# A change to a kernel

A Trainium2 kernel in raw Bass. Each change is traced through the code before it is run; then its result is given, and at the end why.

## The inputs

From the reference program:

~~~python
kernel_name = 'mk_gnn_resnorm_d2_gnn_r8_24be26'
~~~

The reference program's inputs, by name, type and shape:

~~~text
x: float32 [12500, 64]
src: int32 [212500]
dst: int32 [212500]
edge_attr_16: float32 [212500, 16]
L0_gnn_W1: float32 [144, 64]
L0_gnn_b1: float32 [64]
L0_gnn_W2: float32 [144, 64]
L0_gnn_b2: float32 [64]
L0_gnn_W3: float32 [144, 64]
L0_gnn_b3: float32 [64]
L1_gnn_W_edge: float32 [2, 64, 16]
L1_gnn_b_edge: float32 [2, 64]
L1_gnn_W_pre: float32 [2, 64, 192]
L1_gnn_b_pre: float32 [2, 64]
L1_gnn_W_post: float32 [2, 64, 1024]
L1_gnn_b_post: float32 [2, 64]
L1_gnn_W_lin: float32 [2, 64, 64]
L1_gnn_b_lin: float32 [2, 64]
L1_gnn_bn_gamma: float32 [2, 64]
L1_gnn_bn_beta: float32 [2, 64]
~~~

## The kernel

This version passes the check below. Parts that the changes do not touch are left out, as marked.

~~~python
from contextlib import ExitStack
import numpy as np
import concourse.bass as bass
from concourse import mybir
F32 = mybir.dt.float32
I32 = mybir.dt.int32
I16 = mybir.dt.int16
BF16 = mybir.dt.bfloat16
ALU = mybir.AluOpType
ACT = mybir.ActivationFunctionType
AX_X = mybir.AxisListType.X
N, E, D, FE = 12500, 212500, 64, 16
P = 128
G = 8
H = 2
J = G // H
GE = G * P
SLOTS = 4
NG = -(-E // (GE * SLOTS)) * SLOTS
EP = NG * GE
CH = 512
NCH = -(-N // CH)
# ... lines 23 to 28 stand in the diff
EPS_STD = 1e-5
EPS_BN = 1e-5
AVG_LOG = float(np.log(17.0))
LAYERS = 2
def gate(eng):
    eng.nop(nofuse=True)
class Chip:
# ... lines 36 to 38 left out
    def scope(self, ctx):
# ... lines 40 to 42 left out
        sb = lambda name, shape, dt=F32: ctx.enter_context(nc.sbuf_tensor(name + tag, shape, dt))
        ps = lambda name, shape, dt=F32: ctx.enter_context(nc.psum_tensor(name + tag, shape, dt))
        sems = []
        def sem(name):
            sems.append(nc.alloc_semaphore(name + tag))
            return sems[-1]
# ... lines 49 to 53 left out
        return sb, ps, sem
def prepare(chip, dst_pad, flags):
    nc = chip.nc
    with ExitStack() as ctx:
        sb, ps, sem = chip.scope(ctx)
# ... lines 59 to 62 left out
        rows = sb("rows", [1, 2, NG], I32)
# ... lines 64 to 76 left out
        block = ctx.enter_context(nc.Block())
# ... lines 78 to 81 left out
        def _(sp):
            heads = dst_pad[1:1 + EP].rearrange("(a g e) -> a g e", a=1, e=GE)
            sp.dma_start(rows[:, 0, :], heads[:, :, 0], allow_slow_non_contiguous=True).then_inc(s_rows, 16)
            sp.dma_start(rows[:, 1, :], heads[:, :, GE - 1], allow_slow_non_contiguous=True).then_inc(s_rows, 16)
# ... lines 86 to 94 left out
        def _(pool):
            pool.iota(chip.ramp[:, :], [[1, P]], base=0, channel_multiplier=0,
                      allow_small_or_imprecise_dtypes=True)
            pool.iota(chip.shifts[:, :], [[-P, NP // P]], base=0, channel_multiplier=0,
                      allow_small_or_imprecise_dtypes=True)
            pool.memset(chip.ident[:, :], 0.0).then_inc(s_zero, 1)
            pool.wait_ge(s_zero, 1)
            pool.affine_select(out=chip.ident[:, :], in_=chip.ident[:, :], compare_op=ALU.not_equal,
                               fill=1.0, base=0, pattern=[[-1, P]], channel_multiplier=1).then_inc(s_pool, 1)
        @block.vector
# ... lines 105 to 110 stand in the diff
            v.memset(wf[:, 0, 0:1], 1.0)
            v.memset(wf[:, 5, 0:1], 0.0)
            v.tensor_copy(wf[:, 5, 1:], rows[:, 1, :])
            v.tensor_scalar(wf[:, 0, 1:], rows[:, 1, :], 1.0, None, ALU.add).then_inc(s_v, 1)
            v.memset(wf[:, 1, :], 1.0).then_inc(s_v, 1)
            v.wait_ge(s_v, 4)
            v.tensor_tensor_scan(wf[:, 2, :], wf[:, 1, :], wf[:, 5, :], 0.0, ALU.mult, ALU.add).then_inc(s_v, 1)
            v.wait_ge(s_v, 5)
            v.tensor_tensor(wf[:, 3, :], wf[:, 2, :], wf[:, 5, :], ALU.subtract).then_inc(s_v, 1)
            v.tensor_copy(chip.regs[:, 0, :], wf[:, 0, :])
            v.memset(chip.regs[:, 2, 0:1], N)
            v.tensor_copy(chip.regs[:, 2, 1:], rows[:, 0, :])
            v.memset(ones[:, :], 1.0)
            v.tensor_copy(wf[:, 4, 1:], rows[:, 0, :]).then_inc(s_row, 1)
# ... lines 125 to 127 left out
            flat = lambda t: t[:, 1:, :].rearrange("p g j -> p (g j)")
# ... lines 129 to 132 left out
            v.tensor_tensor(chip.dst[:, 1:, :], groups(cur),
                            p_first[:, 0:NG].unsqueeze(2).broadcast_to([P, NG, G]), ALU.subtract).then_inc(s_v, 1)
            v.wait_ge(s_v, 9)
            v.scalar_tensor_tensor(out=flat(chip.last), in0=flat(chip.dst), scalar=1.0, in1=change[:, :],
                                   op0=ALU.add, op1=ALU.mult).then_inc(s_v, 1)
            v.wait_ge(s_v, 10)
            v.tensor_scalar(flat(chip.last), flat(chip.last), -1.0, None, ALU.add).then_inc(s_v, 1)
            v.wait_ge(s_v, 11)
            v.memset(rows[:, 1, 0:1], 0).then_inc(s_free, 1)
# ... lines 142 to 144 left out
            v.tensor_scalar(start[:, :], change[:, :], RESET, None, ALU.mult).then_inc(s_v, 1)
        @block.tensor
        def _(pe):
            pe.wait_ge(s_row, 1)
            pe.matmul(p_first[:, 0:NG], ones[:, :], wf[:, 4, 1:], start=True, stop=True).then_inc(s_first, 1)
def edge_views(src_pad, g):
    return src_pad[bass.ds(g * GE, GE)].rearrange("(h p j) -> p h j", h=H, p=P)
def build_hot(chip, v, hot, table, entry, beyond=None):
    for j in range(G):
        column = table[:, bass.ds(entry, 1), j]
        if beyond is None:
            ins = v.tensor_scalar(hot[:, j, :], chip.ramp[:, :], column, None, ALU.is_equal)
        else:
            ins = v.tensor_scalar(hot[:, j, :], chip.ramp[:, :], column, chip.shifts[:, bass.ds(beyond, 1)],
                                  ALU.subtract, ALU.is_equal)
    return ins
def load_entry(chip, eng, row, entry, low, high):
    return eng.value_load(chip.regs[0:1, row, bass.ds(entry, 1)], min_val=low, max_val=high)
def further_windows(chip, eng, entry, body):
    windows = load_entry(chip, eng, 0, entry, 1, NP // P)
    with eng.If(windows > 1):
# ... lines 166 to 172 stand in the diff
    with ExitStack() as ctx:
        sb, ps, sem = chip.scope(ctx)
        idx = sb("idx", [P, SLOTS, G], I32)
        data = sb("data", [P, SLOTS, G, KC])
# ... lines 177 to 183 stand in the diff
        s_ready = sem("s_ready")
        s_hot = sem("s_hot")
        s_part = sem("s_part")
        s_added = sem("s_added")
        s_hot_x = sem("s_hot_x")
# ... lines 189 to 196 stand in the diff
                    sp.wait_ge(s_hot, g + 1)
                    sp.dma_start(idx[:, r, :].rearrange("p (h j) -> p h j", h=H),
                                 edge_views(src_pad, g)).then_inc(s_idx[r], 16)
                    if first:
                        for h in range(H):
# ... lines 202 to 207 stand in the diff
                for r in range(SLOTS):
                    pool.wait_ge(s_idx[r], k * 16 + 16)
                    gate(pool)
                    for j in range(G):
                        pool.indirect_dma_start(
# ... lines 213 to 218 stand in the diff
                for j in range(G):
# ... lines 220 to 225 stand in the diff
                    g = k * SLOTS + r
                    pe.wait_ge(s_row[r], k * 16 * G + 16 * G)
                    if first:
                        pe.wait_ge(s_ea[r], k * 16 * H + 16 * H)
                    pe.wait_ge(s_hot, g + 3)
                    pe.wait_ge(s_added, g + SLOTS - 1)
                    gate(pe)
                    products(part[:, r % 2], r).then_inc(s_part, 1)
                    def more(n, x):
                        pe.wait_ge(s_hot_x, x)
                        pe.wait_ge(s_added_x, x)
# ... lines 237 to 242 stand in the diff
                at = v.snap((base + n * P).with_bounds(min_val=0, max_val=NP - P))
                return v.tensor_tensor(acc[0:M, bass.ds(at, P)], acc[0:M, bass.ds(at, P)], sums[0:M, 0:P], ALU.add)
            def finish(k, r, g):
                base = load_entry(chip, v, 2, g + 1, 0, N)
                v.wait_ge(s_part, g + 1)
                v.wait_ge(s_added, g + SLOTS)
                add(base, 0, part[:, r % 2]).then_inc(s_added, 1)
                def more(n, x):
                    if_ready = g + SLOTS + 1
                    v.wait_ge(s_added, if_ready)
                    build_hot(chip, v, hot[:, r % 2], chip.dst, g + 1, n).then_inc(s_hot_x, 1)
                    v.wait_ge(s_part_x, x)
                    add(base, n, part_x).then_inc(s_added_x, 1)
                    v.wait_ge(s_added_x, x + 1)
                further_windows(chip, v, g + 1, more)
            v.memset(scratch[:, 1:2], 0.0).then_inc(s_hot, 2)
# ... lines 259 to 264 stand in the diff
                g = k * SLOTS + r
# ... lines 266 to 276 stand in the diff
    pairs = (NCH - start) // 2
    def turn(t):
        for lag, body in stages:
            if 0 <= t - lag < NCH:
                body(t - lag, (t - lag) % 2, (t - lag) // 2)
    for t in range(start):
        turn(t)
    with eng.Fori(0, pairs) as k:
        for t in (start, start + 1):
            for lag, body in stages:
                c = t - lag
                body(k * 2 + c, c % 2, k + c // 2)
    for t in range(start + 2 * pairs, NCH + deep):
        turn(t)
def reused(eng, sem, c):
    if not isinstance(c, int):
        eng.wait_ge(sem, c - 1)
    elif c >= 2:
        eng.wait_ge(sem, c - 1)
def stored(eng, sem, c, n):
    if not isinstance(c, int) or c >= 2:
        eng.wait_ge(sem, n * 16)
def spread(row, c, parts):
    return row[bass.ds(c * CH, CH)].rearrange("(a n) -> a n", a=1).broadcast_to([parts, CH])
def final_count(i):
    return 16 * ((NCH + 1 - i) // 2)
def rows_of(t, c):
    return t[bass.ds(c * CH, CH), :].rearrange("(b p) f -> p b f", p=P)
def degree_rows(chip, rows):
    nc = chip.nc
    R = NP // P
    with ExitStack() as ctx:
        sb, ps, sem = chip.scope(ctx)
        d = sb("d", [P, 7, R])
        one = sb("one", [P, 1])
        s_cnt = sem("s_cnt")
        s_in = sem("s_in")
# ... lines 314 to 316 left out
        s_out = sem("s_out")
        block = ctx.enter_context(nc.Block())
        view = lambda n: rows[n].rearrange("(p r) -> p r", p=P)
        @block.sync
        def _(sp):
            sp.dma_start(rows[0].rearrange("(a n) -> a n", a=1), chip.acc[KC - 1:KC, :]).then_inc(s_cnt, 16)
            sp.wait_ge(s_cnt, 16)
            sp.dma_start(d[:, 0, :], view(0)).then_inc(s_in, 16)
            sp.wait_ge(s_rows, 4)
            for n in range(1, 5):
                sp.dma_start(view(n), d[:, n, :]).then_inc(s_out, 16)
            sp.wait_ge(s_out, 64)
        @block.scalar
        def _(act):
            act.wait_ge(s_deg, 2)
            nc.scalar.activation(d[:, 6, :], d[:, 5, :], ACT.Ln, bias=one[:, 0:1]).then_inc(s_log, 1)
        @block.vector
        def _(v):
            v.memset(one[:, :], 1.0).then_inc(s_deg, 1)
            v.wait_ge(s_in, 16)
# ... lines 337 to 339 left out
            v.reciprocal(d[:, 1, :], d[:, 5, :]).then_inc(s_rows, 1)
            v.wait_ge(s_log, 1)
            v.wait_ge(s_rows, 2)
            v.reciprocal(d[:, 3, :], d[:, 6, :]).then_inc(s_deg, 1)
# ... lines 344 to 439 stand in the diff
    PIECES = 4
    W = R // PIECES
    with ExitStack() as ctx:
        sb, ps, sem = chip.scope(ctx)
        a = sb("a", [P, PIECES, W, D])
        b = sb("b", [P, PIECES, W, D])
        sq = sb("sq", [P, W, D])
        mean = sb("mean", [P, PIECES, W])
        var = sb("var", [P, PIECES, W])
        eps = sb("eps", [P, 1])
        s_a = [sem(f"s_a{n}") for n in range(PIECES)]
        s_v = sem("s_v")
        s_sd = sem("s_sd")
        s_var = sem("s_var")
        s_norm = sem("s_norm")
        s_out = sem("s_out")
        block = ctx.enter_context(nc.Block())
        view = lambda t: t.rearrange("(p q w) f -> q p (w f)", p=P, w=W)
        flat = lambda t, n: t[:, n].rearrange("p w f -> p (w f)")
        @block.sync
        def _(sp):
            for n in range(PIECES):
                sp.dma_start(flat(a, n), view(a_rows)[n]).then_inc(s_a[n], 16)
                sp.dma_start(flat(b, n), view(b_rows)[n]).then_inc(s_a[n], 16)
            for n in range(PIECES):
                sp.wait_ge(s_norm, n + 1)
                sp.dma_start(view(out_rows)[n], flat(b, n)).then_inc(s_out, 16)
            sp.wait_ge(s_out, 16 * PIECES)
        @block.scalar
        def _(act):
            for n in range(PIECES):
                act.wait_ge(s_var, n + 1)
                nc.scalar.activation(var[:, n, :], var[:, n, :], ACT.Sqrt, bias=eps[:, 0:1],
                                     scale=1.0 / D).then_inc(s_sd, 1)
        @block.vector
        def _(v):
            steps = [0]
            def then(ins):
                steps[0] += 1
                ins.then_inc(s_v, 1)
                v.wait_ge(s_v, steps[0])
            then(v.memset(eps[:, :], EPS_LN))
            def finish(n):
                v.wait_ge(s_sd, n + 1)
                then(v.reciprocal(var[:, n, :], var[:, n, :]))
                r3 = var[:, n, :].unsqueeze(2).broadcast_to([P, W, D])
                v.tensor_tensor(b[:, n], a[:, n], r3, ALU.mult).then_inc(s_norm, 1)
            for n in range(PIECES):
                v.wait_ge(s_a[n], 32)
                then(v.tensor_tensor(a[:, n], a[:, n], b[:, n], ALU.add))
                then(v.tensor_reduce(mean[:, n, :], a[:, n], AX_X, ALU.add))
                then(v.tensor_scalar(mean[:, n, :], mean[:, n, :], 1.0 / D, None, ALU.mult))
                m3 = mean[:, n, :].unsqueeze(2).broadcast_to([P, W, D])
                then(v.tensor_tensor(a[:, n], a[:, n], m3, ALU.subtract))
                then(v.tensor_tensor(sq[:, :, :], a[:, n], a[:, n], ALU.mult))
                v.tensor_reduce(var[:, n, :], sq[:, :, :], AX_X, ALU.add).then_inc(s_var, 1)
                if n:
                    finish(n - 1)
            finish(PIECES - 1)
class PnaWeights:
    def __init__(self, sb):
        self.edge = sb("w_edge_feat", [FE, D])
# ... lines 502 to 511 left out
def pna_weights(chip, w, layer, We, be, Wp, bp, Wo, bo, Wl, bl, bn_g, bn_b):
    nc = chip.nc
    AGG = 5 * D
    with ExitStack() as ctx:
        sb, ps, sem = chip.scope(ctx)
# ... lines 517 to 525 left out
        s_w = sem("s_w")
# ... lines 527 to 530 left out
        block = ctx.enter_context(nc.Block())
        col = lambda t: t[layer].rearrange("(f a) -> f a", a=1)
        @block.sync
        def _(sp):
            blocks = lambda t: t.rearrange("f (b c) -> f b c", c=D)
# ... lines 536 to 542 left out
            for to, of in loads:
                sp.dma_start(to, of).then_inc(s_w, 16)
            sp.wait_ge(s_w, 16 * len(loads))
# ... lines 546 to 549 left out
        low, high, both = slice(0, D), slice(D, P), slice(0, P)
        @block.tensor
        def _(pe):
            pe.wait_ge(s_w, 16 * 18)
            for n, (t, at, m) in enumerate(cuts):
                last = pe.transpose(turned(n, slice(0, m)), t[:, at:at + m], chip.ident[0:D, 0:D])
            last.then_inc(s_t, 1)
            pe.wait_ge(s_embed, 1)
            pe.matmul(p_e[0:FE, 0:D], we[:, :], embed[:, 0:D], start=True, stop=True)
            pe.matmul(p_e[:, D:D + 1], embed[:, :], be_c[:, :], start=True, stop=True).then_inc(s_fold, 1)
        @block.scalar
        def _(act):
            act.wait_ge(s_t, 1)
            nc.scalar.copy(embed[:, D:], turned(2, low))
            nc.scalar.copy(embed[:, 0:D], turned(2, low)).then_inc(s_embed, 1)
# ... lines 565 to 580 left out
        def _(v):
            v.memset(w.wide[D:, 2, D:], 0.0).then_inc(s_zero, 1)
def source_table(chip, w, x_rows, q_rows):
    nc = chip.nc
    with ExitStack() as ctx:
        sb, ps, sem = chip.scope(ctx)
        xin = sb("xin", [P, 2, B, D])
        xt = sb("xt", [D, 2, CH])
        stage = sb("stage", [P, 2, B, D])
        p_x = ps("p_x", [D, 2, CH])
        p_q = ps("p_q", [P, 2, CH])
        s_in = [sem(f"s_in{i}") for i in (0, 1)]
        s_turn = sem("s_turn")
        s_xt = sem("s_xt")
        s_q = sem("s_q")
        s_stage = sem("s_stage")
        s_out = [sem(f"s_out{i}") for i in (0, 1)]
        block = ctx.enter_context(nc.Block())
        @block.sync
        def _(sp):
            def load(c, i, n):
                reused(sp, s_turn, c)
                gate(sp)
                sp.dma_start(xin[:, i], rows_of(x_rows, c)).then_inc(s_in[i], 16)
            def store(c, i, n):
                sp.wait_ge(s_stage, c + 1)
                gate(sp)
                sp.dma_start(rows_of(q_rows, c), stage[:, i]).then_inc(s_out[i], 16)
            pipeline(sp, (0, load), (3, store))
            for i in (0, 1):
                sp.wait_ge(s_out[i], final_count(i))
        @block.tensor
        def _(pe):
            def turn(c, i, n):
                pe.wait_ge(s_in[i], n * 16 + 16)
                reused(pe, s_xt, c)
                gate(pe)
                for b in range(B):
                    t = pe.transpose(p_x[:, i, b * P:(b + 1) * P], xin[:, i, b, :], chip.ident[:, :])
                t.then_inc(s_turn, 1)
# ... lines 621 to 630 left out
        def _(act):
            def evict(c, i, n):
                act.wait_ge(s_turn, c + 1)
                reused(act, s_q, c)
                nc.scalar.copy(xt[:, i, :], p_x[:, i, :]).then_inc(s_xt, 1)
            pipeline(act, (1, evict))
        @block.vector
        def _(v):
            def to_rows(c, i, n):
                v.wait_ge(s_q, c + 1)
                stored(v, s_out[i], c, n)
                v.tensor_copy(stage[:, i, :, :],
                              p_q[:, i, 0:B * D].rearrange("p (b f) -> p b f", b=B)).then_inc(s_stage, 1)
            pipeline(v, (2, to_rows))
def pna_pass(chip, w, q_rows, src_pad, ea_t, flags):
    nc = chip.nc
    acc = chip.acc2
    with ExitStack() as ctx:
        sb, ps, sem = chip.scope(ctx)
# ... lines 650 to 659 left out
        scratch = sb("scratch", [1, 8])
        p_feat = ps("p_feat", [P, CH])
        p_flag = ps("p_flag", [P, GE])
        p_turn = ps("p_turn", [P, GE])
        p_back = ps("p_back", [P, GE])
# ... lines 665 to 674 left out
        s_turn = sem("s_turn")
        s_run = sem("s_run")
        s_back = sem("s_back")
# ... lines 678 to 680 left out
        s_added = sem("s_added")
        s_hot_x = sem("s_hot_x")
        s_part_x = sem("s_part_x")
        s_added_x = sem("s_added_x")
        block = ctx.enter_context(nc.Block())
        last_k = NG // SLOTS - 1
# ... lines 687 to 705 left out
        def _(pool):
            with pool.Fori(0, NG // SLOTS) as k:
                for r in range(SLOTS):
                    pool.wait_ge(s_idx[r], k * 16 + 16)
                    gate(pool)
                    for j in range(G):
                        pool.indirect_dma_start(
                            out=data[:, r, j, :], out_offset=None, in_=q_rows[:, :],
                            in_offset=bass.IndirectOffsetOnAxis(ap=idx[:, r, j:j + 1], axis=0),
                        ).then_inc(s_row[r], 16)
# ... lines 716 to 733 left out
            def turn_back(e, par):
                pe.wait_ge(s_run, e + 1)
                pe.wait_ge(s_bcopy, e + 1)
                gate(pe)
                for j in range(G):
                    at = (j // J) * CH + j % J
                    b = pe.transpose(p_back[:, j * P:(j + 1) * P], run[:, par, at:at + CH - J + 1:J],
                                     chip.ident[:, :])
                b.then_inc(s_back, 1)
# ... lines 743 to 775 left out
                def turn():
                    pe.wait_ge(s_split, i + 1)
                    gate(pe)
                    for j in range(G):
                        at = (j // J) * CH + j % J
                        m = pe.transpose(p_turn[:, at:at + CH - J + 1:J],
                                         t3[:, r, j, 0:2, :].rearrange("p b f -> p (b f)"), chip.ident[:, :])
                    m.then_inc(s_turn, 1)
# ... lines 784 to 802 left out
            def body(k, r, has_next):
                i = k * SLOTS + r
                if has_next:
                    copy_flags(i + 1, r + 1)
                copy_back(i)
                if has_next:
                    split(i + 1, (r + 1) % SLOTS)
# ... lines 810 to 860 left out
def pna_nodes(chip, w, x_rows, rows):
    nc = chip.nc
    acc = chip.acc2
    low, high = slice(0, D), slice(D, P)
    cnt_row, rden_row, has_row, att_row, amp_row = (rows[n] for n in range(5))
    with ExitStack() as ctx:
        sb, ps, sem = chip.scope(ctx)
        xin = sb("xin", [P, 2, B, 2, D])
        xt = sb("xt", [D, 2, CH])
        cnt = sb("cnt", [D, 2, CH])
        rden = sb("rden", [P, 2, CH])
        has = sb("has", [P, 2, CH])
# ... lines 873 to 886 left out
        s_in = [sem(f"s_in{i}") for i in (0, 1)]
# ... lines 888 to 891 left out
        block = ctx.enter_context(nc.Block())
# ... lines 893 to 914 left out
            def turn(c, i, n):
                pe.wait_ge(s_in[i], n * 48 + 48)
                reused(pe, s["xt"], c)
                gate(pe)
                for b in range(B):
                    t = pe.transpose(p_x[:, i, b * P:(b + 1) * P],
                                     xin[:, i, b, :, :].rearrange("p a f -> p (a f)"), chip.ident[:, :])
                t.then_inc(s["turn"], 1)
# ... lines 923 to 949 left out
        def _(act):
# ... lines 951 to 954 left out
            def node_part(c, i, n):
                act.wait_ge(s["p"], c + 1)
                reused(act, s["stats"], c)
                nc.scalar.activation(pn[:, i, :], p_p[:, :], ACT.Identity,
                                     bias=w.node_bias[:, 0:1]).then_inc(s["pn"], 1)
            def deviation(c, i, n):
                act.wait_ge(s["var"], c + 1)
                nc.scalar.activation(stat_b[high, i, :], stat_b[high, i, :], ACT.Sqrt,
                                     bias=eps[high, 0:1]).then_inc(s["sd"], 1)
            def bias(c, i, n):
                act.wait_ge(s["post"], c + 1)
                reused(act, s["lin"], c)
                nc.scalar.activation(z[low, i, :], p_wide[low, i, :], ACT.Identity,
                                     bias=w.post_bias[:, 0:1]).then_inc(s["z"], 1)
# ... lines 969 to 973 left out
            def result(c, i, n):
                act.wait_ge(s["lin"], c + 1)
                nc.scalar.activation(acc[low, 0, bass.ds(c * CH, CH)], p_lin[:, :], ACT.Identity,
                                     bias=w.lin_bias[:, 0:1]).then_inc(s["end"], 1)
# ... lines 978 to 980 left out
        def _(v):
# ... lines 982 to 986 left out
            def variance(c, i, n):
# ... lines 988 to 991 left out
                v.tensor_scalar(stat_b[high, i, :], stat_b[high, i, :], 0.0, None, ALU.max).then_inc(s["var"], 1)
            def stats(c, i, n):
# ... lines 994 to 996 left out
                v.wait_ge(s_in[i], n * 48 + 48)
                v.tensor_tensor(has[:, i, :], has[:, i, :], pn[:, i, :], ALU.mult).then_inc(s["hasp"], 1)
                v.tensor_tensor(stat_c[low, i, :], cnt[:, i, :], pn[low, i, :], ALU.mult).then_inc(s["cp"], 1)
# ... lines 1000 to 1006 left out
            def scale(c, i, n):
                v.wait_ge(s["post"], c + 1)
                v.wait_ge(s_sc[i], n * 32 + 32)
                reused(v, s["lin"], c)
                v.tensor_tensor(z[high, i, :], scales[high, i, :], p_wide[high, i, :], ALU.mult)
                v.tensor_tensor(z2[:, i, :], scales[low, i, :], p_att[:, i, :], ALU.mult).then_inc(s["zz"], 1)
            v.memset(eps[:, :], EPS_STD).then_inc(s["eps"], 1)
            pipeline(v, (1, moments), (2, variance), (2, stats), (3, scale))
def batch_norm_stats(chip, w, scale, shift):
    nc = chip.nc
    x = chip.acc2[0:D, 0, 0:N]
    with ExitStack() as ctx:
        sb, ps, sem = chip.scope(ctx)
# ... lines 1020 to 1024 left out
        block = ctx.enter_context(nc.Block())
        @block.vector
        def _(v):
            v.memset(c[:, 5:6], EPS_BN)
            v.tensor_reduce(c[:, 0:1], x, AX_X, ALU.add).then_inc(s_v, 1)
            v.wait_ge(s_v, 1)
            v.tensor_scalar(c[:, 1:2], c[:, 0:1], -1.0 / N, None, ALU.mult).then_inc(s_mean, 1)
# ... lines 1032 to 1034 left out
            v.tensor_tensor(scale[:, :], c[:, 4:5], w.gamma[:, :], ALU.mult).then_inc(s_v, 1)
# ... lines 1036 to 1039 left out
        def _(act):
            act.wait_ge(s_mean, 1)
            nc.scalar.activation(chip.acc2[0:D, 1, 0:N], x, ACT.Square, bias=c[:, 1:2],
                                 accum_out=c[:, 2:3]).then_inc(s_sq, 1)
            act.wait_ge(s_sq, 1)
            nc.scalar.activation(c[:, 3:4], c[:, 2:3], ACT.Sqrt, bias=c[:, 5:6], scale=1.0 / N).then_inc(s_sd, 1)
def batch_norm_rows(chip, scale, shift, out_rows, next_w=None, q_rows=None):
    nc = chip.nc
    with ExitStack() as ctx:
        sb, ps, sem = chip.scope(ctx)
        xt = sb("xt", [D, 2, CH])
        stage = sb("stage", [P, 2, B, D])
# ... lines 1052 to 1054 left out
        s_x = sem("s_x")
        s_turn = sem("s_turn")
        s_stage = sem("s_stage")
        s_q = sem("s_q")
        s_q_stage = sem("s_q_stage")
        s_out = [sem(f"s_out{i}") for i in (0, 1)]
        s_q_out = [sem(f"s_q_out{i}") for i in (0, 1)]
        block = ctx.enter_context(nc.Block())
        @block.scalar
        def _(act):
            def normalise(c, i, n):
                reused(act, s_q if next_w else s_turn, c)
                nc.scalar.activation(xt[:, i, :], chip.acc2[0:D, 0, bass.ds(c * CH, CH)], ACT.Relu,
                                     bias=shift[:, 0:1], scale=scale[:, 0:1]).then_inc(s_x, 1)
            def q_to_rows(c, i, n):
                act.wait_ge(s_q, c + 1)
                stored(act, s_q_out[i], c, n)
                nc.scalar.copy(q_stage[:, i, :, :],
                               p_q[:, i, 0:B * D].rearrange("p (b f) -> p b f", b=B)).then_inc(s_q_stage, 1)
            pipeline(act, (0, normalise), *([(1, q_to_rows)] if next_w else []))
        @block.tensor
        def _(pe):
            def turn_back(c, i, n):
                pe.wait_ge(s_x, c + 1)
# ... lines 1079 to 1083 left out
                t.then_inc(s_turn, 1)
# ... lines 1085 to 1093 left out
        def _(v):
            def to_rows(c, i, n):
                v.wait_ge(s_turn, c + 1)
                stored(v, s_out[i], c, n)
                v.tensor_copy(stage[:, i, :, :],
                              p_x[:, i, 0:B * D].rearrange("p (b f) -> p b f", b=B)).then_inc(s_stage, 1)
            pipeline(v, (1, to_rows))
        @block.sync
        def _(sp):
            def store(c, i, n):
                sp.wait_ge(s_stage, c + 1)
                gate(sp)
                sp.dma_start(rows_of(out_rows, c), stage[:, i]).then_inc(s_out[i], 16)
                if next_w:
                    sp.wait_ge(s_q_stage, c + 1)
                    gate(sp)
                    sp.dma_start(rows_of(q_rows, c), q_stage[:, i]).then_inc(s_q_out[i], 16)
            pipeline(sp, (2, store))
            for i in (0, 1):
                sp.wait_ge(s_out[i], final_count(i))
                if next_w:
                    sp.wait_ge(s_q_out[i], final_count(i))
def gnn(nc, x_pad, src_pad, dst_pad, ea_pad, ea_t, W1, b1, W2, b2, W3, b3, We, be, Wp, bp, Wo, bo, Wl, bl,
        bn_g, bn_b, out):
    chip = Chip(nc)
    flags = nc.dram_tensor("flags", [EP], BF16, kind="Internal").ap()
    rows = nc.dram_tensor("node_rows", [5, NP], F32, kind="Internal").ap()
    h1 = nc.dram_tensor("h1_rows", [NP, D], F32, kind="Internal").ap()
    h2 = nc.dram_tensor("h2_rows", [NP, D], F32, kind="Internal").ap()
    h3 = nc.dram_tensor("h3_rows", [NP, D], F32, kind="Internal").ap()
    x1 = nc.dram_tensor("x1_rows", [NP, D], F32, kind="Internal").ap()
    x2 = nc.dram_tensor("x2_rows", [NP, D], F32, kind="Internal").ap()
    x3 = nc.dram_tensor("x3_rows", [NP, D], F32, kind="Internal").ap()
    q_rows = nc.dram_tensor("q_rows", [NP, D], F32, kind="Internal").ap()
    with ExitStack() as ctx:
        sb, ps, sem = chip.scope(ctx)
        chip.ramp = sb("ramp", [P, P])
        chip.shifts = sb("shifts", [P, NP // P])
        chip.ident = sb("ident", [P, P])
# ... lines 1133 to 1138 stand in the diff
            pna_weights(chip, w, layer, We, be, Wp, bp, Wo, bo, Wl, bl, bn_g, bn_b)
# ... lines 1140 to 1152 stand in the diff
            sb, ps, sem = chip.scope(l1)
            chip.acc2 = sb("acc2", [P, 2, NP])
            scale = sb("scale", [D, 1])
            shift = sb("shift", [D, 1])
            for w, next_w, x_rows, y_rows in ((ws[0], ws[1], x1, x2), (ws[1], None, x2, x3)):
                pna_pass(chip, w, q_rows, src_pad, ea_t, flags)
                pna_nodes(chip, w, x_rows, rows)
                batch_norm_stats(chip, w, scale, shift)
                batch_norm_rows(chip, scale, shift, y_rows, next_w, q_rows)
        residual_norm(chip, x1, x3, out)
_NAMES = ["L0_gnn_W1", "L0_gnn_b1", "L0_gnn_W2", "L0_gnn_b2", "L0_gnn_W3", "L0_gnn_b3",
          "L1_gnn_W_edge", "L1_gnn_b_edge", "L1_gnn_W_pre", "L1_gnn_b_pre", "L1_gnn_W_post",
          "L1_gnn_b_post", "L1_gnn_W_lin", "L1_gnn_b_lin", "L1_gnn_bn_gamma", "L1_gnn_bn_beta"]
def kernel(**inputs):
    import numpy as _np
    import concourse.bacc as _bacc
    from concourse import mybir as _mybir
    from concourse.bass_utils import run_bass_kernel_spmd as _run
# ... lines 1171 to 1175 left out
    arrays_in = {
        "x_pad": _np.concatenate([x, _np.zeros((NP - N, D), x.dtype)]),
        "src_pad": _np.concatenate([src, _np.zeros((EP - E,), src.dtype)]),
        "dst_pad": _np.concatenate([_np.full((1,), -1, dst.dtype), dst, _np.full((EP - E,), N, dst.dtype),
                                    _np.full((1,), N + 1, dst.dtype)]),
        "ea_pad": _np.concatenate([ea, _np.zeros((EP - E, FE), ea.dtype)]),
# ... lines 1182 to 1193 left out
~~~

## The check

Each version is built for the chip and then run in the instruction-level simulator with its race detector on. The run must end, and the outputs must be finite and agree with the reference within bounds. A version can fail by a data race, a semaphore race, a deadlock, NaN or inf, wrong values, a read of memory that it has not written, or a refusal by the build. The simulator fills memory that was never written with NaN and refuses most reads of bytes that still belong to an earlier tile.

## Change 1, to the kernel above

~~~diff
--- before.py
+++ after.py
@@ -23,6 +23,8 @@
 NP = NCH * CH
 assert N + P <= NP
 B = CH // P
+BLOCKS = -(-N // P)
+TURNS = NG // SLOTS
 KC = D + FE + 1
 RESET = -float(2.0 ** 127)
 EPS_LN = 1e-5
@@ -105,6 +107,11 @@
         def _(v):
             v.wait_ge(s_rows, 32)
             v.tensor_tensor(rows[:, 1, :], rows[:, 1, :], rows[:, 0, :], ALU.subtract).then_inc(s_v, 1)
+            for row in (0, 1):
+                v.memset(chip.blocks[:, row, 0:2], 0)
+                first = rows[:, 0, SLOTS - row::SLOTS]
+                v.tensor_scalar(chip.blocks[:, row, 2:2 + first.shape[-1]], first, 7, None, ALU.arith_shift_right)
+                v.memset(chip.blocks[:, row, 2 + first.shape[-1]:], BLOCKS)
             v.wait_ge(s_v, 1)
             v.tensor_scalar(rows[:, 1, :], rows[:, 1, :], 7, None, ALU.arith_shift_right).then_inc(s_v, 1)
             v.wait_ge(s_v, 2)
@@ -166,7 +173,15 @@
         before = load_entry(chip, eng, 1, entry, 0, NG * NP // P)
         with eng.Fori(1, windows) as n:
             body(n, eng.snap((before + n).with_bounds(min_val=1, max_val=NG * NP // P)))
-def sum_pass(chip, table, src_pad, ea_pad, first):
+def finished_blocks(chip, eng, lag, k, body, ready=None):
+    bound = lambda at: eng.value_load(chip.blocks[0:1, lag, bass.ds(at, 1)], min_val=0, max_val=BLOCKS)
+    low, high = bound(k + 1), bound(k + 2)
+    with eng.If(high > low):
+        if ready:
+            ready()
+        with eng.Fori(low, high) as c:
+            body(c.with_bounds(min_val=0, max_val=BLOCKS - 1) if hasattr(c, "with_bounds") else c)
+def conv_pass(chip, table, src_pad, ea_pad, W, bias, out_rows, relu, first=False):
     nc = chip.nc
     acc = chip.acc
     M = KC if first else D
@@ -177,7 +192,29 @@
         hot = sb("hot", [P, 2, G, P])
         part = ps("part", [P, 2, CH])
         part_x = ps("part_x", [P, CH])
-        scratch = sb("scratch", [1, 2])
+        wa = sb("wa", [D, D])
+        wsum = sb("wsum", [KC, D + 1])
+        h_in = sb("h_in", [P, D])
+        sums = sb("sums", [KC, P])
+        h_t = sb("h_t", [D, P])
+        part_s = sb("part_s", [P, D + 1])
+        conv = sb("conv", [P, D])
+        p_turn = ps("p_turn", [D, CH])
+        p_sums = ps("p_sums", [P, CH])
+        p_own = ps("p_own", [P, CH])
+        s_sums = sem("s_sums")
+        s_w = sem("s_w")
+        s_pick = sem("s_pick")
+        s_copy = sem("s_copy")
+        s_h_turn = sem("s_h_turn")
+        s_h_t = sem("s_h_t")
+        s_conv = sem("s_conv")
+        s_cnt = sem("s_cnt")
+        s_x = sem("s_x")
+        s_pre = sem("s_pre")
+        s_h = sem("s_h")
+        s_out = sem("s_out")
+        scratch = sb("scratch", [1, 3])
         s_idx = [sem(f"s_idx{r}") for r in range(SLOTS)]
         s_ea = [sem(f"s_ea{r}") for r in range(SLOTS)]
         s_row = [sem(f"s_row{r}") for r in range(SLOTS)]
@@ -189,8 +226,13 @@
         s_part_x = sem("s_part_x")
         s_added_x = sem("s_added_x")
         block = ctx.enter_context(nc.Block())
+        h_row = lambda c: chip.h[:, bass.ds(c, 1), :].rearrange("p a f -> p (a f)")
         @block.sync
         def _(sp):
+            def store(c):
+                sp.wait_ge(s_h, c + 2)
+                gate(sp)
+                sp.dma_start(out_rows[bass.ds(c * P, P), :], h_row(c)).then_inc(s_out, 16)
             with sp.Fori(0, NG // SLOTS) as k:
                 for r in range(SLOTS):
                     g = k * SLOTS + r
@@ -202,6 +244,9 @@
                             sp.dma_start(data[:, r, J * h:J * h + J, D:D + FE],
                                          ea_pad[bass.ds(g * GE + h * J * P, J * P), :]
                                          .rearrange("(p j) f -> p j f", p=P)).then_inc(s_ea[r], 16)
+                finished_blocks(chip, sp, 0, k - 1, store)
+            finished_blocks(chip, sp, 0, TURNS - 1, store)
+            sp.wait_ge(s_out, 16 * BLOCKS)
         @block.gpsimd
         def _(pool):
             with pool.Fori(0, NG // SLOTS) as k:
@@ -213,6 +258,30 @@
                             out=data[:, r, j, 0:D], out_offset=None, in_=table[:, :],
                             in_offset=bass.IndirectOffsetOnAxis(ap=idx[:, r, j:j + 1], axis=0),
                         ).then_inc(s_row[r], 16)
+        @block.scalar
+        def _(act):
+            act.dma_start(wa[:, :], W[0:D, :]).then_inc(s_w, 16)
+            act.dma_start(wsum[0:D + FE, 0:D], W[D:, :]).then_inc(s_w, 16)
+            act.dma_start(wsum[KC - 1:KC, 0:D], bias.rearrange("(a f) -> a f", a=1)).then_inc(s_w, 16)
+            nc.scalar.copy(wsum[:, D:], chip.ident[0:KC, KC - 1:KC]).then_inc(s_pick, 1)
+            if first:
+                act.dma_start(chip.h[:, :, :], table[0:BLOCKS * P, :].rearrange("(c p) f -> p c f", p=P))\
+                   .then_inc(s_x, 16)
+                act.wait_ge(s_x, 16)
+            def stage(c):
+                act.wait_ge(s_h, c + 1)
+                nc.scalar.copy(h_in[:, :], h_row(c))
+                nc.scalar.copy(sums[:, :], acc[0:KC, bass.ds(c * P, P)]).then_inc(s_copy, 1)
+                act.wait_ge(s_h_turn, c + 1)
+                nc.scalar.copy(h_t[:, :], p_turn[:, 0:P]).then_inc(s_h_t, 1)
+            with act.Fori(0, TURNS) as k:
+                def summed():
+                    e = (k + 1) * SLOTS
+                    total = (load_entry(chip, act, 0, e, 1, NP // P)
+                             + load_entry(chip, act, 1, e, 0, NG * NP // P))
+                    act.wait_ge(s_added, e + SLOTS)
+                    act.wait_ge(s_added_x, act.snap(total.with_bounds(min_val=1, max_val=NG * NP // P)))
+                finished_blocks(chip, act, 0, k, stage, summed)
         @block.tensor
         def _(pe):
             def products(out, r):
@@ -220,6 +289,16 @@
                     mm = pe.matmul(out[0:M, 0:P], data[:, r, j, 0:M], hot[:, r % 2, j, :],
                                    start=(j == 0), stop=(j == G - 1))
                 return mm
+            def convolve(c):
+                pe.wait_ge(s_copy, c + 1)
+                gate(pe)
+                pe.transpose(p_turn[:, 0:P], h_in[:, :], chip.ident[:, :]).then_inc(s_h_turn, 1)
+                pe.matmul(p_sums[:, 0:D + 1], sums[:, :], wsum[:, :], start=True, stop=True).then_inc(s_sums, 1)
+                pe.wait_ge(s_h_t, c + 1)
+                gate(pe)
+                pe.matmul(p_own[:, 0:D], h_t[:, :], wa[:, :], start=True, stop=True).then_inc(s_conv, 1)
+            pe.wait_ge(s_w, 48)
+            pe.wait_ge(s_pick, 1)
             pe.wait_ge(s_ready, 1)
             with pe.Fori(0, NG // SLOTS) as k:
                 for r in range(SLOTS):
@@ -237,6 +316,7 @@
                         gate(pe)
                         products(part_x, r).then_inc(s_part_x, 1)
                     further_windows(chip, pe, g + 1, more)
+                finished_blocks(chip, pe, 0, k, convolve)
         @block.vector
         def _(v):
             def add(base, n, sums):
@@ -259,6 +339,7 @@
             v.memset(data[:, :, :, KC - 1:KC], 1.0).then_inc(s_ready, 1)
             v.memset(acc[0:M, :], 0.0).then_inc(s_added, SLOTS)
             v.memset(scratch[:, 0:1], 0.0).then_inc(s_added_x, 1)
+            v.memset(scratch[:, 2:3], 0.0).then_inc(s_h, 1)
             last_k = NG // SLOTS - 1
             build_hot(chip, v, hot[:, 0], chip.dst, 1).then_inc(s_hot, 1)
             def body(k, r, ahead):
@@ -266,11 +347,29 @@
                 if ahead:
                     build_hot(chip, v, hot[:, (r + 1) % 2], chip.dst, g + 2).then_inc(s_hot, 1)
                 finish(k, r, g)
+            def rows(c):
+                v.wait_ge(s_sums, c + 1)
+                v.tensor_copy(part_s[:, :], p_sums[:, 0:D + 1]).then_inc(s_cnt, 1)
+                v.wait_ge(s_cnt, c + 1)
+                v.wait_ge(s_conv, c + 1)
+                cnt = part_s[:, D:D + 1]
+                if first:
+                    v.tensor_copy(chip.cnt[:, bass.ds(c, 1)], cnt)
+                out = conv[:, :] if relu else h_row(c)
+                ins = v.scalar_tensor_tensor(out=out, in0=p_own[:, 0:D], scalar=cnt, in1=part_s[:, 0:D],
+                                             op0=ALU.mult, op1=ALU.add)
+                if relu:
+                    ins.then_inc(s_pre, 1)
+                    v.wait_ge(s_pre, c + 1)
+                    ins = v.tensor_scalar(h_row(c), conv[:, :], 0.0, None, ALU.max)
+                ins.then_inc(s_h, 1)
             with v.Fori(0, last_k) as k:
                 for r in range(SLOTS):
                     body(k, r, True)
+                finished_blocks(chip, v, 0, k, rows)
             for r in range(SLOTS):
                 body(last_k, r, r < SLOTS - 1)
+            finished_blocks(chip, v, 0, last_k, rows)
 def pipeline(eng, *stages):
     deep = max(lag for lag, _ in stages)
     start = deep + 2
@@ -344,96 +443,6 @@
             v.tensor_scalar(d[:, 4, :], d[:, 6, :], 1.0 / AVG_LOG, None, ALU.mult).then_inc(s_rows, 1)
             v.wait_ge(s_deg, 3)
             v.tensor_scalar(d[:, 3, :], d[:, 3, :], AVG_LOG, None, ALU.mult).then_inc(s_rows, 1)
-def conv_nodes(chip, h_rows, cnt_row, W, bias, out_rows, relu):
-    nc = chip.nc
-    acc = chip.acc
-    with ExitStack() as ctx:
-        sb, ps, sem = chip.scope(ctx)
-        wa = sb("wa", [D, D])
-        wsum = sb("wsum", [KC, D])
-        hin = sb("hin", [P, 2, B, D])
-        cnt = sb("cnt", [D, 2, CH])
-        hc = sb("hc", [D, 2, CH])
-        ot = sb("ot", [D, 2, CH])
-        stage = sb("stage", [P, 2, B, D])
-        p_h = ps("p_h", [D, 2, CH])
-        p_out = ps("p_out", [D, 2, CH])
-        p_back = ps("p_back", [P, 2, CH])
-        s_w = sem("s_w")
-        s_in = [sem(f"s_in{i}") for i in (0, 1)]
-        s_turn = sem("s_turn")
-        s_hc = sem("s_hc")
-        s_sum = sem("s_sum")
-        s_ot = sem("s_ot")
-        s_back = sem("s_back")
-        s_stage = sem("s_stage")
-        s_out = [sem(f"s_out{i}") for i in (0, 1)]
-        block = ctx.enter_context(nc.Block())
-        @block.sync
-        def _(sp):
-            def load(c, i, n):
-                reused(sp, s_turn, c)
-                gate(sp)
-                sp.dma_start(hin[:, i], rows_of(h_rows, c)).then_inc(s_in[i], 16)
-                reused(sp, s_hc, c)
-                gate(sp)
-                sp.dma_start(cnt[:, i, :], spread(cnt_row, c, D)).then_inc(s_in[i], 16)
-            def store(c, i, n):
-                sp.wait_ge(s_stage, c + 1)
-                gate(sp)
-                sp.dma_start(rows_of(out_rows, c), stage[:, i]).then_inc(s_out[i], 16)
-            sp.dma_start(wa[:, :], W[0:D, :]).then_inc(s_w, 16)
-            sp.dma_start(wsum[0:D + FE, :], W[D:, :]).then_inc(s_w, 16)
-            sp.dma_start(wsum[KC - 1:KC, :], bias.rearrange("(a f) -> a f", a=1)).then_inc(s_w, 16)
-            pipeline(sp, (0, load), (4, store))
-            for i in (0, 1):
-                sp.wait_ge(s_out[i], final_count(i))
-        @block.tensor
-        def _(pe):
-            def turn(c, i, n):
-                pe.wait_ge(s_in[i], n * 32 + 32)
-                reused(pe, s_hc, c)
-                gate(pe)
-                for b in range(B):
-                    t = pe.transpose(p_h[:, i, b * P:(b + 1) * P], hin[:, i, b, :], chip.ident[:, :])
-                t.then_inc(s_turn, 1)
-            def convolve(c, i, n):
-                pe.wait_ge(s_hc, c + 1)
-                reused(pe, s_ot, c)
-                gate(pe)
-                pe.matmul(p_out[:, i, :], wsum[:, :], acc[0:KC, bass.ds(c * CH, CH)], start=True, stop=False)
-                pe.matmul(p_out[:, i, :], wa[:, :], hc[:, i, :], start=False, stop=True).then_inc(s_sum, 1)
-            def turn_back(c, i, n):
-                pe.wait_ge(s_ot, c + 1)
-                reused(pe, s_stage, c)
-                gate(pe)
-                for b in range(B):
-                    t = pe.transpose(p_back[:, i, b * D:(b + 1) * D], ot[:, i, b * P:(b + 1) * P],
-                                     chip.ident[0:D, 0:D])
-                t.then_inc(s_back, 1)
-            pe.wait_ge(s_w, 48)
-            pipeline(pe, (2, convolve), (3, turn_back), (1, turn))
-        @block.scalar
-        def _(act):
-            def evict(c, i, n):
-                act.wait_ge(s_sum, c + 1)
-                reused(act, s_back, c)
-                nc.scalar.activation(ot[:, i, :], p_out[:, i, :],
-                                     ACT.Relu if relu else ACT.Copy).then_inc(s_ot, 1)
-            pipeline(act, (2, evict))
-        @block.vector
-        def _(v):
-            def scale(c, i, n):
-                v.wait_ge(s_turn, c + 1)
-                v.wait_ge(s_in[i], n * 32 + 32)
-                reused(v, s_sum, c)
-                v.tensor_tensor(hc[:, i, :], cnt[:, i, :], p_h[:, i, :], ALU.mult).then_inc(s_hc, 1)
-            def to_rows(c, i, n):
-                v.wait_ge(s_back, c + 1)
-                stored(v, s_out[i], c, n)
-                v.tensor_copy(stage[:, i, :, :],
-                              p_back[:, i, 0:B * D].rearrange("p (b f) -> p b f", b=B)).then_inc(s_stage, 1)
-            pipeline(v, (1, scale), (3, to_rows))
 def residual_norm(chip, a_rows, b_rows, out_rows):
     nc = chip.nc
     R = NP // P
@@ -1133,6 +1142,7 @@
         chip.dst = sb("dst", [P, NG + 1, G])
         chip.last = sb("last", [P, NG + 1, G])
         chip.regs = sb("regs", [1, 3, NG + 1], I32)
+        chip.blocks = sb("blocks", [1, 2, TURNS + 3], I32)
         prepare(chip, dst_pad, flags)
         ws = [PnaWeights(chip.scope(ctx)[0]) for _ in range(LAYERS)]
         for layer, w in enumerate(ws):
@@ -1140,13 +1150,12 @@
         with ExitStack() as l0:
             sb, ps, sem = chip.scope(l0)
             chip.acc = sb("acc", [P, NP])
-            sum_pass(chip, x_pad, src_pad, ea_pad, True)
+            chip.h = sb("h", [P, BLOCKS, D])
+            chip.cnt = sb("cnt", [P, BLOCKS])
+            conv_pass(chip, x_pad, src_pad, ea_pad, W1, b1, h1, True, first=True)
             degree_rows(chip, rows)
-            conv_nodes(chip, x_pad, rows[0], W1, b1, h1, True)
-            sum_pass(chip, h1, src_pad, ea_pad, False)
-            conv_nodes(chip, h1, rows[0], W2, b2, h2, True)
-            sum_pass(chip, h2, src_pad, ea_pad, False)
-            conv_nodes(chip, h2, rows[0], W3, b3, h3, False)
+            conv_pass(chip, h1, src_pad, ea_pad, W2, b2, h2, True)
+            conv_pass(chip, h2, src_pad, ea_pad, W3, b3, h3, False)
         residual_norm(chip, x_pad, h3, x1)
         source_table(chip, ws[0], x1, q_rows)
         with ExitStack() as l1:
~~~

### Trace

1. The hunks, in order.
- Constants: `BLOCKS = -(-N // P)` and `TURNS = NG // SLOTS`.
- `prepare`: fills int32 `chip.blocks` [1, 2, TURNS+3] from `rows[:, 0, :]`.
- `finished_blocks` is added; `sum_pass` becomes `conv_pass`.
- Buffers: `wa`, `wsum`, `h_in`, `sums`, `h_t`, `part_s`, `conv`; PSUM `p_turn`, `p_sums`, `p_own`; twelve semaphores; `scratch` grows to 3.
- SP stores blocks, ACT stages them, PE convolves, DVE makes rows in `chip.h`.
- `conv_nodes` is removed.
- `gnn`: allocates `chip.blocks`, `chip.h` and `chip.cnt`; makes three `conv_pass` calls, with `degree_rows` after the first.

2. Constants. 212500 / 4096 = 51.9, so NG = 208 and TURNS = 52. NCH = 25, so NP = 12800. BLOCKS = 98, and 98 * 128 = 12544.

3. The block table. For row 0, `rows[:, 0, 4::4]` has 51 entries (groups 4 to 204), landing at 2..52; 53 and 54 get 98. Row 1 has 52 entries at 2..53, then one at 54. Both fit 55 entries. `rows` is read after `v.wait_ge(s_rows, 32)`, and the in-place subtract touches only row 1 of `rows`, so the source is stable.

4. Are the ranges right? Turn 0 takes blocks[1] = 0 to blocks[2] = first destination of group 4 >> 7. Turn 25 takes blocks[26] (group 100) to blocks[27] (group 104). Turn 51 takes blocks[52] (group 204) to blocks[53] = 98. SP uses k-1, so its first trip is 0 to 0, and a last call with 51 covers the tail. Every block 0..97 is visited once on each engine.

5. Can ACT read a block that is still being summed? `s_added` starts at 4 and gains one per group. After turn k it is 4 + 4(k+1), exactly `e + SLOTS`. `s_added_x` starts at 1. Entry e belongs to group e-1, and its windows (1 + extras) plus the extras before it give the count after that group, provided regs row 1 holds the exclusive scan; that copy is left out. It matches `v.wait_ge(s_added_x, x + 1)`. Later groups start at or above high * 128, given sorted destinations, so their adds touch other columns.

6. Single-buffered handoff. `s_h` starts at 1. For c = 0, ACT passes `s_h >= 1`, fills `h_in` and `sums`, and raises `s_copy` to 1. PE transposes and forms `p_sums`; ACT copies `h_t`; PE forms `p_own`; DVE waits `s_sums`, `s_cnt`, `s_conv` and raises `s_h` to 2. For c = 50, ACT needs `s_h >= 51`, that is, rows(49) finished, which followed both matmuls and the `p_turn` copy. For c = 97 it needs 98. That chain closes reuse of `h_in`, `sums`, `h_t`, all three PSUM tiles, `part_s` and `conv`.

7. Could the engines cycle? ACT needs the sums of turn k, which DVE finishes before `rows`. PE reaches `convolve` after the parts of turn k. SP's stores for turn k-1 follow the index loads of turn k. The load for r = 3 needs `s_hot >= 4k+4`, the hot of group 4k+1, built in `body(k, 0)` before its `finish`. DVE never waits for a store, so no cycle appears.

8. Shapes and rules. `sums` [81,128] with `wsum` [81,65] gives [128,65]; `h_t` [64,128] with `wa` [64,64] gives [128,64]. W[D:] has 80 rows, bias is row 80, and the last column picks the count through `ident[0:KC, KC-1:KC]`. PSUM: 2+1+1+1+1 = 6 of the 8 banks that the Trainium skill's PSUM page gives. `scalar_tensor_tensor` has one PSUM input, the limit that page states. The result cnt*(h@wa) + sums@wsum matches the removed algebra. `chip.h` adds 98*64*4 = 25088 bytes per partition beside a 51200-byte `acc`; growth is far from the 208 KiB usable.

9. First readers. In the first pass `chip.h` is loaded from `table[0:BLOCKS * P, :]` under `s_x`; later passes read what `rows` wrote. Rows 64..80 of `acc` survive because later memsets cover `acc[0:M]` with M = 64. `degree_rows` reads `chip.acc[KC - 1:KC, :]`, wholly zeroed by the first pass's memset.

10. Which DRAM rows did the removed block write? `conv_nodes` stored `rows_of(out_rows, c)` for all 25 chunks of 512: rows 0..12799. The new store is `out_rows[bass.ds(c * P, P), :]` for c = 0..97, the last covering 12416..12543. SP's closing `sp.wait_ge(s_out, 16 * BLOCKS)` confirms 98 stores. Rows 12544..12799 of `h1`, `h2` and `h3`, Internal tensors, get no writer.

11. Does anything read that tail? Gathers from `h1` and `h2` use source indices below N, with padding 0, so they stay in written rows. `residual_norm(chip, x_pad, h3, x1)` does not: `view` splits its table as `(p q w) f` with p = 128, q = 4, w = 25, all 12800 rows. Row 12544 is 125*100 + 44, so partition 125 from row 44 and partitions 126 and 127 of `b` come from unwritten `h3`. The load is `sp.dma_start(flat(b, n), view(b_rows)[n])`, and the add `a[:, n], b[:, n]` consumes it at n = 0 already (partitions 126, 127). No printed line initialises the `h3` tail.

12. Would it stay harmless? Those rows are padding, and batch norm uses columns 0:N, so real rows might stay clean. But never-written memory holds NaN in this check, and the read itself happens on every schedule.

13. Weighing. Ordering, arithmetic and capacity closed. The certain fault is that 256 rows of `h3` lose their writer while the first `residual_norm` still loads them. It is met at that load or at the add after it, as a read of never-written memory; NaN on the way is the near alternative label. Forecast: G.

Verdict before the run: it reads memory that it has not written, or goes out of bounds (chance of passing: 8 in 100).

### Result

The version produced NaN or inf.

~~~text
NonfiniteError: h3_rows has 3200 nan elements, 1.5625%
~~~

## Trying a fix

Steps 10 and 11 found this. The 3200 NaN elements are 2 partitions (126 and 127) of 25 * 64 values; 1.5625% is their share of piece 0's 128 * 1600 = 204800. `BLOCKS` must span all `NP` rows, which mends `h1` and `h2` too.

~~~diff
--- before.py
+++ after.py
@@ -24,5 +24,5 @@
 assert N + P <= NP
 B = CH // P
-BLOCKS = -(-N // P)
+BLOCKS = NP // P
 TURNS = NG // SLOTS
 KC = D + FE + 1
~~~

`BLOCKS` becomes 100, so the last turn also handles blocks 98 and 99 and all 12800 rows are stored. Their sums and counts are zero, which leaves the bias, finite as in the removed block. The highest column read is 12799, inside `acc` and `x_pad`. The semaphore targets follow `BLOCKS`, and `chip.h` grows by 512 bytes per partition. The remaining risk is a later fault that the NaN report hid. Chance of passing: 92 in 100.

The patched version passed the check.

The run confirms that storing all 12800 rows cures the NaN (not run on a chip). The change's narrowing to 98 blocks is given up. "must span all `NP` rows" is too strong: zeroing the `h3` tail would also do. `h1` and `h2` needed no mending: their only printed readers are the gathers of step 11, which stay below row N. "which leaves the bias" is false: `bias` is row `KC - 1` of `wsum`, multiplied by the count, so those rows come out zero.

## Why change 1 failed

The 98 blocks write rows 0..12543 of `h3`, and `residual_norm` loads all 12800. Under this check every row of an Internal tensor that a load reads needs an earlier writer, padding included; the NaN fill of never-written memory is the checker's. Before the change, `conv_nodes` ran over whole chunks of 512 and so wrote the padding.

On a chip (not run) stale bytes would reach only padding rows in the printed lines: layer norm is row-wise, the 128-row transposes keep 12544 and above apart, and statistics use `0:N`. Some `pna_nodes` lines are left out.

The trace in hindsight. Steps 10 and 11 decided it, and the patched version bears them out. The label missed: step 13 and the verdict put a never-written read first and NaN as the near alternative, and the message reports NaN. Step 5 rests on the left-out copy into regs row 1; the pass of the patched version is consistent with it. Step 12 left "real rows might stay clean" open, and neither run settles it, since the patched version leaves no such bytes.

To carry over. When a change narrows a store loop from padded chunks to only the needed blocks, compare the rows written with the rows every later reader of that Internal tensor loads, padding included.
